# A change to a kernel

A Trainium2 kernel in raw Bass. Each change is traced through the code before it is run; then its result is given, and at the end why.

## The inputs

From the reference program:

~~~python
kernel_name = 'mk_pixart_seq_d1_seqx_r4_8f379d'
~~~

The reference program's inputs, by name, type and shape:

~~~text
x: float32 [8, 512, 256]
cond_1024: float32 [8, 256]
ctx_1024: float32 [8, 64, 256]
L0_xcond_ln_gamma: float32 [256]
L0_xcond_ln_beta: float32 [256]
L0_xcond_Wq: float32 [256, 256]
L0_xcond_Wk: float32 [256, 256]
L0_xcond_Wv: float32 [256, 256]
L0_xcond_router_W: float32 [768, 3]
L0_xcond_router_b: float32 [3]
L0_xcond_e_w1: float32 [3, 768, 512]
L0_xcond_e_b1: float32 [3, 512]
L0_xcond_e_w2: float32 [3, 512, 256]
L0_xcond_e_b2: float32 [3, 256]
L0_xcond_gate_w1: float32 [768, 256]
L0_xcond_gate_b1: float32 [256]
L0_xcond_gate_w2: float32 [256, 256]
L0_xcond_gate_b2: float32 [256]
L0_xcond_out_w: float32 [256, 256]
L0_xcond_out_b: float32 [256]
~~~

## The kernel

This version passes the check below. Parts that the changes do not touch are left out, as marked.

~~~python
from contextlib import ExitStack
import concourse.bass as bass
from concourse import mybir
F32 = mybir.dt.float32
F32R = mybir.dt.float32r
ALU = mybir.AluOpType
ACT = mybir.ActivationFunctionType
AX_X = mybir.AxisListType.X
PART = 128
LN_EPS = 1e-05
SPLIT_PASSES = ((0, 0), (0, 1), (1, 0))
HI, LO = 0, 1
def build(nc, x, cond, ctx, ln_gamma, ln_beta, Wq, Wk, Wv, router_W, router_b,
          e_w1, e_b1, e_w2, e_b2, gate_w1, gate_b1, gate_w2, gate_b2, out_w, out_b, out):
    B, T, H = x.shape
    NP = ctx.shape[1]
    E, _, R = e_w1.shape
    KC = H // PART
    NT = T // PART
    GB = H // PART
    EB = R // PART
    NB = GB + E * EB
    NCOL = NB * PART
    RP = 4
    TURN0 = 1
# ... lines 26 to 28 left out
    FIRST = [0] + [GB + EB * e for e in range(E)]
# ... lines 30 to 36 left out
    QUADS = 4
    QROWS = PART // QUADS
# ... lines 39 to 43 left out
    with es:
        def sb(name, shape, dt=F32):
            return es.enter_context(nc.sbuf_tensor(name, shape, dt))
        def sem(name):
            return es.enter_context(nc.semaphore(name))
        NJ = T // QROWS
        HRING = 3
        SC = NP + 2 * RP
# ... lines 52 to 54 left out
        VCOLS = [slice(0, ROUTER.stop)] + [slice(VGAP + c.start, VGAP + c.stop) for c in COLS[1:]]
        VDST = [COLS[0]] + VCOLS[1:]
        NROWS = NB + 4 * KC + E * KC + B * KC
# ... lines 58 to 60 left out
        cols = sb("cols", [PART, NROWS])
# ... lines 62 to 64 left out
        w2 = sb("w2", [PART, 2, E * EB, H], F32R)
        gw2 = sb("gw2", [PART, 2, GB, H], F32R)
        vw = sb("vw", [PART, 2, NCOL], F32R)
        nx = sb("nx", [PART, 2, 2, KC, T], F32R)
# ... lines 69 to 72 left out
        xn = sb("xn", [PART, NT, H])
# ... lines 74 to 83 left out
        xhat0 = quad[:, :, :].rearrange("p j c -> p (j c)").rearrange("p (t h) -> p t h", t=NT)
        quad_blocks = quad[:, :, :].rearrange("p j (k a) -> p k j a", k=KC)
        xq_blocks = xq[:, :, :].rearrange("p j (k a) -> p k j a", k=KC)
        warm = h[:, HRING - 1, LO, 0:2 * PART]
# ... lines 88 to 94 left out
        RK = 3 * KC
        router_rows = hf[0:RK, 0, PART:PART + E * PART]
        gw2_raw = hf[:, 1, :].rearrange("p (k n) -> p k n", k=GB)
        C_B1, C_GAMMA, C_BETA = 0, NB, NB + KC
        C_B2 = C_BETA + KC
# ... lines 100 to 102 left out
        wr = sb("wr", [PART, 3 * KC, RP])
        rb_bc = sb("rb_bc", [8, E])
        lb = sb("lb", [8, RP])
        lb_diag = sb("lb_diag", [8, B, RP])
        lb_bc = sb("lb_bc", [PART, B, RP])
# ... lines 108 to 113 stand in the diff
        lg = sb("lg", [QROWS, NJ, RP])
        lge = sb("lge", [QROWS, NJ, E])
        ph_pair = sb("ph_pair", [2 * QROWS, RP * NJ])
        ph, phT = ph_pair[0:QROWS, :], ph_pair[QROWS:2 * QROWS, :]
        ph_et = ph[:, 0:E * NJ].rearrange("p (e j) -> p j e", j=NJ)
        red_nx = sb("red_nx", [PART, E, NT])
        rg = sb("rg", [PART, KC, E - 1])
        CT = 32
# ... lines 122 to 125 left out
        prod = nxf[:, :, :].rearrange("p k n -> p (k n)").rearrange("p (t i c) -> p t i c", t=NT, i=KC)
        xn_parts = xn[:, :, :].rearrange("p t (i c) -> p t i c", i=KC)
        rdiff_dram = nc.dram_tensor("rdiff_dram", [E - 1, H], F32, kind="Internal").ap()
        xhat_dram = nc.dram_tensor("xhat_dram", [T, H], F32, kind="Internal").ap()
        prob_dram = nc.dram_tensor("prob_dram", [RP, T], F32, kind="Internal").ap()
        WORK = 5120 + 8
        gap = sb("gap", [PART, 8])
        raw = ExitStack()
        w1v = raw.enter_context(nc.sbuf_tensor("w1v", [PART, KC, VCOL], F32))
        vT = raw.enter_context(nc.sbuf_tensor("vT", [PART, KC, B * NP], F32))
        STAGES = 3
# ... lines 137 to 145 stand in the diff
        wqT = work[:, 4608:5120].rearrange("p (k n) -> p k n", k=KC)
        acc = work[:, 0:1024].rearrange("p (m t) -> p m t", m=KC)
        tg = work[:, 1024:2048].rearrange("p (m t) -> p m t", m=KC)
        tmp = work[:, 2048:3072].rearrange("p (m t) -> p m t", m=KC)
        p_bc = [work[:, 3072:3584], p_bc12[:, 0, :], p_bc12[:, 1, :]]
# ... lines 151 to 153 left out
        ow_in = work[:, 3072:3584].rearrange("p (k n) -> p k n", k=KC)
        ow_raw = work[:, 3584:4096].rearrange("p (k n) -> p k n", k=KC)
        ewT = work[:, 4096:5120].rearrange("p (k n) -> p k n", k=KC)
        raw.close()
        w1v_lo = sb("w1v_lo", [PART, KC, VCOL], F32R)
        vT_lo = sb("vT_lo", [PART, KC, B * NP], F32R)
# ... lines 160 to 163 left out
        HIGHS = KC * VGATE + KC * (B * NP - PART)
        assert HIGHS + H == WORK - 3584
# ... lines 166 to 168 left out
        VREST = KC * (B * NP - PART)
        w1v_hi = [work_hi[:, VREST:VREST + KC * VGATE].rearrange("p (k n) -> p k n", k=KC)] \
            + [stage_hi[:, i, :, :] for i in HI_STAGE[1:]]
        vT_hi = work_hi[:, 0:VREST].rearrange("p (k n) -> p k n", k=KC)
        VSPLITS = ("w1v1", "w1v3", "w1v2", "w1v0", "vT")
        VSPLIT = {n: i + 1 for i, n in enumerate(VSPLITS)}
        bank = [es.enter_context(nc.psum_tensor(f"bank{i}", [PART, 512], F32)) for i in range(8)]
        GT_BANK = (4, 6)
        PAIR_BANK = (7, 7, 7, 7)
        FIRST_PAIR_BANK = (4, 3, 7, 7)
        B2_BANK = 6
        ZBIAS_BANK = (2, 5, 7, 7)
        ZB, AB, MB = (0, 1, 2), (3, 4, 5), (6, 7)
        LAST_BANKS = (AB[2], MB[1], AB[0], AB[1])
        assert (2 * (NG * B - 1)) % 3 == 2
        s_x = sem("s_x")
        s_x1w, s_x1r = sem("s_x1w"), sem("s_x1r")
        s_xhw, s_xhr, s_turn, s_xq = (sem(n) for n in ("s_xhw", "s_xhr", "s_turn", "s_xq"))
        s_pw, s_pbc, s_phc = sem("s_pw"), sem("s_pbc"), sem("s_phc")
        s_rows, s_eb2, s_wk, s_wq, s_wv = (sem(n) for n in ("s_rows", "s_eb2", "s_wk", "s_wq", "s_wv"))
        s_ctx = [sem(f"s_ctx{n}") for n in range(2)]
# ... lines 190 to 195 left out
        s_prep = sem("s_prep")
        s_warm = sem("s_warm")
        s_pv = sem("s_pv")
        s_pa = sem("s_pa")
# ... lines 200 to 206 left out
        s_ewT, s_ehi, s_elo = sem("s_ewT"), sem("s_ehi"), sem("s_elo")
        s_owhi, s_owlo = sem("s_owhi"), sem("s_owlo")
        s_fold, s_fhi, s_flo = sem("s_fold"), sem("s_fhi"), sem("s_flo")
        s_ve, s_rstd, s_xhat = sem("s_ve"), sem("s_rstd"), sem("s_xhat")
        s_xT, s_nf, s_nhi, s_nlo = sem("s_xT"), sem("s_nf"), sem("s_nhi"), sem("s_nlo")
# ... lines 212 to 217 stand in the diff
        s_h = sem("s_h")
        s_hlo = sem("s_hlo")
        s_w2f = sem("s_w2f")
        s_w2 = sem("s_w2")
        s_acc = sem("s_acc")
# ... lines 223 to 229 left out
        staged = [("n", 0), ("c", 0), ("n", 1), ("c", 1), ("w2", 0), ("n", 2), ("c", 2), ("w2", 1),
                  ("n", 3), ("c", 3), ("w2", 2)]
# ... lines 232 to 318 left out
            steps += sums
            return steps
        def run_plan(steps, engine, b, j, when):
            for name, *args in plan(engine, b, j, when):
# ... lines 323 to 330 stand in the diff
            return (s_x1r, 16 * QUADS) if b == TURN0 else (s_xhr, 16 * QUADS * (b - TURN0))
        def quad_rows(v):
            if len(v.shape) == 2:
                return v.rearrange("(q k a) n -> k q a n", k=KC, a=QROWS)
            return v.rearrange("(q k a) -> k q a", k=KC, a=QROWS)
        def quad_cols(m):
            return m.rearrange("p (q k a) -> p k q a", k=KC, a=QROWS)
        small = {"gate_b1": (C_B1, gate_b1.rearrange("(r c) -> r c", c=PART)),
                 "e_b1": (C_B1 + GB, e_b1.rearrange("e (i c) -> (e i) c", c=PART)),
                 "gamma": (C_GAMMA, quad_rows(ln_gamma)),
                 "beta": (C_BETA, quad_rows(ln_beta)),
# ... lines 342 to 345 left out
        def load_router(eng):
            eng.dma_start(router_rows[0:KC, :].rearrange("k (q c) -> k q c", q=QUADS),
                          router_W[0:H, :].rearrange("(q k a) e -> k q (a e)", k=KC, a=QROWS)).then_inc(s_rows, 16)
# ... lines 349 to 361 left out
        def quad_view(tokens, q):
            cols = slice(q * (H // QUADS), (q + 1) * (H // QUADS))
# ... lines 364 to 368 left out
        def turn_x(eng, b):
# ... lines 370 to 372 left out
            written, turned = (s_x1w, s_x1r) if b == TURN0 else (s_xhw, s_xhr)
            eng.dma_start(xhat_dram.rearrange("(t p) h -> p t h", p=PART), xn[:, :, :]).then_inc(written, 16)
            if b == TURN0:
                eng.wait_ge(s_xT, 1)
            else:
                eng.wait_ge(s_turn, b - TURN0)
# ... lines 379 to 381 left out
            for q in range(QUADS):
                eng.dma_start(quad_of(quad, q), quad_view(xhat_dram, q)).then_inc(turned, 16)
        @blk.sync
        def _(sp):
# ... lines 386 to 391 stand in the diff
                    sp.wait_ge(s_rsum, (E - 1) * (b - STACK0))
                by_rows = "(p t) h -> p t h" if b < TURN0 else "(t p) h -> p t h"
                sp.dma_start(xn[:, :, :], x[b].rearrange(by_rows, p=PART)).then_inc(s_x, 16)
            def load_xq(b):
                if b >= 1:
                    sp.wait_ge(s_out, 16 * QUADS * b)
                for q in range(QUADS):
                    sp.dma_start(quad_of(xq, q), quad_view(x[b], q)).then_inc(s_xq, 16)
            def store_p(b):
                sp.wait_ge(s_ph, b + 1)
                if b >= 1:
                    sp.wait_ge(s_pbc, 32 * b)
                sp.dma_start(prob_dram.rearrange("e (j b) -> (e j) b", b=QROWS).rearrange("(g c) b -> c g b", c=QROWS),
                             phT[:, :].rearrange("c (g b) -> c g b", b=QROWS)).then_inc(s_pw, 16)
            def load_p(b):
                sp.wait_ge(s_pw, 16 * (b + 1))
                if b >= 1:
                    sp.wait_ge(s_comb, 2 * E * b)
                else:
                    sp.wait_ge(s_owq, KC)
                sp.dma_start(p_bc[0], prob_dram[0].partition_broadcast(PART)).then_inc(s_pbc, 16)
# ... lines 413 to 419 left out
            def load_w1v(g):
                sp.dma_start(w1v[:, :, VDST[g]], square(first_layer(g, 1))).then_inc(s_w1v[g], 16)
            def load_staged(kind, g):
                u = staged.index((kind, g))
                if u >= STAGES:
                    before, bg = staged[u - STAGES]
                    if before == "n":
                        sp.wait_ge(s_w1lo, bg + 1)
                    elif before == "c":
                        sp.wait_ge(s_zbc, bg + 1)
                    else:
                        sp.wait_ge(s_ewT, bg + 1)
# ... lines 432 to 437 left out
                if kind == "w2":
                    dst = stage[:, u % STAGES, :, :].rearrange("p k n -> p (k n)").rearrange(
                        "p (j c) -> p j c", c=H // QUADS)
                    for q in range(QUADS):
                        sp.dma_start(quad_of(dst, q), quad_view(e_w2[g], q)).then_inc(s_stage[u % STAGES], 16)
                    return
                sp.dma_start(stage[:, u % STAGES, :, 0:COUNT[g] * PART], square(first_layer(g, 2))).then_inc(s_stage[u % STAGES], 16)
            def load_vw(b, g):
                sp.wait_ge(s_plo, NG * (b // 2) + g + 1)
                sp.wait_ge(s_phi, NG * (b // 2) + g + 1)
                if b >= 1:
                    sp.wait_ge(s_z, NB * (b - 1) + FIRST[g] + COUNT[g])
                r = NP * (b % 2)
                for half in range(2):
                    sp.dma_start(vw[NP * half:NP * (half + 1), :, COLS[g]].bitcast(F32),
                                 vw_pair[r:r + NP, :, VDST[g]].bitcast(F32))\
                      .then_inc(s_dup[g], 16)
                if g == 0:
                    if b >= 1:
                        sp.wait_ge(s_lg, b)
                    for half in range(2):
                        sp.dma_start(vr[NP * half:NP * (half + 1), NP:SC].rearrange("p (a c) -> p a c", a=2).bitcast(F32),
                                     vw_pair[r:r + NP, :, ROUTER].bitcast(F32)).then_inc(s_vr, 16)
            ctx_rows = ctx.rearrange("b q h -> (b q) h")
            sp.dma_start(wk_raw, Wk.rearrange("(p k) n -> p k n", p=PART)).then_inc(s_wk, 16)
            sp.dma_start(wq_raw, Wq.rearrange("(p k) n -> p k n", p=PART)).then_inc(s_wq, 16)
            for n in range(2):
                sp.dma_start(ctx_raw[:, 2 * n:2 * n + 2, :],
# ... lines 466 to 471 stand in the diff
            load_w1v(1)
            load_staged("c", 0)
            load_staged("n", 1)
            load_w1v(2)
            load_staged("c", 1)
            load_staged("w2", 0)
# ... lines 478 to 483 left out
            load_staged("w2", 1)
# ... lines 485 to 493 left out
            def store(b):
                sp.wait_ge(s_o, KC * (b + 1))
                for q in range(QUADS):
                    sp.dma_start(quad_view(out[b], q), quad_of(xq, q)).then_inc(s_out, 16)
            def store_half(b, m):
                sp.wait_ge(s_o, KC * b + m + 1)
# ... lines 500 to 502 left out
            for b in range(B):
# ... lines 504 to 517 left out
                if b + 2 < B:
                    turn_x(sp, b + 2)
# ... lines 520 to 523 left out
                    load_vw(b + 1, 3)
                if more:
                    store_p(b + 1)
                if more and b != 1:
                    load_vw(b + 1, 3)
# ... lines 529 to 534 stand in the diff
            return h[:, s % HRING, part, :]
        last_w2 = nxf[:, 0, 0:H]
        @blk.tensor
        def _(pe):
            readers = {}
            def take(i, last_reader=None):
                if i in readers:
                    pe.wait_ge(*readers[i])
                readers[i] = last_reader
                return bank[i]
            def split_product(dst, pairs, first=True, last=True):
                n = len(pairs) * len(SPLIT_PASSES)
                i = 0
                for lhs, rhs in pairs:
                    for a, c in SPLIT_PASSES:
                        mm = pe.matmul(dst, lhs(a), rhs(c), start=first and i == 0, stop=last and i == n - 1)
                        i += 1
# ... lines 552 to 557 stand in the diff
                        mm = pe.transpose(dst[:, t:NT * PART:NT], xhat0[:, t, k * PART:(k + 1) * PART], ident[:, :])
                mm.then_inc(s_xT, 1)
            def scores(b):
                dst = take(MB[0], (s_lgq, b + 1))
                if b >= STACK0:
                    for part, ready in ((HI, s_nhi), (LO, s_nlo)):
                        for k in range(KC):
                            pe.wait_ge(ready, KC * b + k + 1)
                            mm = pe.matmul(dst[0:2 * NP, :], qk_pair[:, k, b - STACK0, :, :].rearrange("p a n -> p (a n)"),
                                           nx[:, b % 2, part, k, :], start=part == HI and k == 0,
                                           stop=part == LO and k == KC - 1, skip_group_check=True)
                    mm.then_inc(s_sc, 1)
                    return
                for k in range(KC):
                    pe.wait_ge(s_nhi, KC * b + k + 1)
                    for w in (HI, LO):
                        pe.matmul(dst[0:SC, :], qkr[:, w, k, b, :], nx[:, b % 2, HI, k, :], start=k == 0 and w == HI,
                                  stop=False, skip_group_check=True)
                for k in range(KC):
                    pe.wait_ge(s_nlo, KC * b + k + 1)
                    mm = pe.matmul(dst[0:SC, :], qkr[:, HI, k, b, :], nx[:, b % 2, LO, k, :], start=False, stop=False,
                                   skip_group_check=True)
                mm.then_inc(s_sc, 1)
# ... lines 581 to 585 left out
            def pair_product(pair, g):
# ... lines 587 to 592 left out
                if pair == 0:
                    for k in range(KC):
                        mm = pe.matmul(dst[:, 0:n], vT[:, k, 0:PART], w1v[:, k, VCOLS[g]],
                                       start=k == 0, stop=k == KC - 1)
                else:
# ... lines 598 to 604 left out
                    mm = split_product(dst[:, 0:n], [(lambda part, k=k: v[part][:, k, :],
                                                      lambda part, k=k: w[part][:, k, :]) for k in range(KC)])
                mm.then_inc(s_vwp, 1)
            def w2_fold(e):
# ... lines 609 to 613 left out
                for i in range(EB):
# ... lines 615 to 618 left out
                    if e == 0:
                        for k in range(KC):
                            mm = pe.matmul(to, ewT[:, k, rows], ow_raw[:, k, :], start=k == 0, stop=k == KC - 1)
                    else:
                        mm = split_product(to, [(lambda part, k=k: ew[part][:, k, rows],
                                                 lambda part, k=k: ow[part][:, k, :]) for k in range(KC)])
                    if i % 2 == 1:
                        mm.then_inc(s_fold, 1)
            def anchor_product(g):
# ... lines 628 to 630 left out
                for k in range(KC):
                    for c in range(COUNT[g]):
                        mm = pe.matmul(dst[c * CT:(c + 1) * CT, 0:PART], cond_cols[:, k, :],
                                       stage[:, i, k, c * PART:(c + 1) * PART], start=k == 0, stop=k == KC - 1,
                                       skip_group_check=True)
                mm.then_inc(s_zbc, 1)
            def anchor_turn(g):
                pe.wait_ge(s_zcp, g + 1)
                n = COUNT[g] * CT
                pe.transpose(bank[ZBIAS_BANK[g]][:, PART:PART + n], z_rows[0:n, :], ident[0:n, 0:n]).then_inc(s_zbt, 1)
            def b2_product():
                pe.wait_ge(s_owq, KC)
                pe.wait_ge(s_pv, PV["cols"])
                dst = take(B2_BANK, (s_b2o, 1))
                for m in range(KC):
                    for k in range(KC):
                        mm = pe.matmul(dst[:, m * E:(m + 1) * E], ow_raw[:, k, m * PART:(m + 1) * PART],
                                       cols[:, C_B2 + k * E:C_B2 + (k + 1) * E], start=k == 0, stop=k == KC - 1)
                mm.then_inc(s_b2p, 1)
            steps = {"sc": scores, "lg": logits, "vwp": pair_product,
                     "b2": b2_product, "fold": w2_fold, "zb": anchor_product, "zt": anchor_turn}
            done = 0
            def prep(name, mm):
                nonlocal done
# ... lines 655 to 665 stand in the diff
                    for k in range(KC):
                        mm = pe.transpose(dst[:, j * H + k:(j + 1) * H:KC], raw[:, k, j * PART:(j + 1) * PART], ident[:, :])
                prep(name, mm)
            def keep_busy(n):
                for _ in range(n):
                    pe.matmul(bank[7][:, 0:2 * PART], warm[:, 0:PART], warm, start=True, stop=True)
            pe.wait_ge(s_warm, 1)
            keep_busy(12)
            pe.wait_ge(s_pool0, 2)
            pe.wait_ge(s_wk, 16)
            turn("wkT", 0, (s_pv, PV["wkT"]), wk_raw)
            pe.wait_ge(s_wq, 16)
            turn("wqT", 1, (s_pa, PA["wqT"]), wq_raw)
# ... lines 679 to 690 stand in the diff
                                       quad_cols(wqT[:, k, :])[:, i, :, :], start=k == 0, stop=k == KC - 1)
                prep(f"gT{i}", mm)
            keep_busy(2)
            context(0)
            pe.wait_ge(s_pv, PV["wkT"])
            pe.wait_ge(s_pa, PA["wqT"])
            weight_product(0)
# ... lines 698 to 710 stand in the diff
            dst = take(5, (s_pv, PV["cols"]))
            pe.transpose(dst[:, 0:NROWS], rows, ident[0:NROWS, 0:NROWS])
            for e in range(E):
                mm = pe.transpose(dst[:, NROWS + e * RK:NROWS + (e + 1) * RK], router_rows[:, e:E * PART:E],
# ... lines 715 to 722 stand in the diff
            pe.wait_ge(s_pv, PV["cols"])
            pe.wait_ge(s_betas, 1)
            dst = take(5, (s_pv, PV["lb"]))
            for k in range(KC):
                pe.matmul(dst[0:B, 0:RP], cond_cols[:, k, 0:B], wr[:, 2 * KC + k, :], start=k == 0, stop=False)
            for k in range(KC):
                mm = pe.matmul(dst[0:B, 0:RP], betas[:, k, :], wr[:, k, :], start=False, stop=k == KC - 1)
            prep("lb", mm)
            pe.wait_ge(s_pv, PV["qk1"])
# ... lines 732 to 734 left out
            pe.wait_ge(s_pv, PV["lb"])
            prep("lb_bc", pe.matmul(take(5, (s_pv, PV["lb_bc"]))[:, 0:B * RP], ones8[:, :],
                                    lb_diag[:, :, :].rearrange("p b c -> p (b c)"), start=True, stop=True))
            pe.wait_ge(s_pa, PA["vT1"])
# ... lines 739 to 741 left out
            def first_layer_nx(s):
# ... lines 743 to 747 left out
                if j == 0:
                    pe.wait_ge(s_nlo, KC * (b + 1))
                    pe.wait_ge(s_nhi, KC * (b + 1))
# ... lines 751 to 753 left out
                block = slice(j * PART, (j + 1) * PART)
                split_product(dst, [(lambda part, k=k: w1n[:, part, k, block],
                                     lambda part, k=k: nx[:, b % 2, part, k, :]) for k in range(KC)], last=False)
            def first_layer_evidence(s):
# ... lines 758 to 763 left out
                for part in (HI, LO):
                    mm = pe.matmul(bank[ZB[s % 3]][:, :], vw[:, part, j * PART:(j + 1) * PART],
                                   wT[:, b % 2, :], start=False, stop=part == LO)
                mm.then_inc(s_z, 1)
            def second_half(s, m):
# ... lines 769 to 775 left out
                for i, (w, a) in enumerate(SPLIT_PASSES):
                    lhs = gw2[:, w, c, half] if g == 0 else w2[:, w, j - GB, half]
                    mm = pe.matmul(bank[place][:, :], lhs, h_tile(s, a), start=c == 0 and i == 0,
                                   stop=c == COUNT[g] - 1 and i == 2)
                return mm
            def second_layer(s):
# ... lines 782 to 791 left out
                for m in range(KC):
                    mm = second_half(s, m)
                    if m == 0 and c == COUNT[g] - 1:
                        mm.then_inc(s_acc, 1)
                if c == COUNT[g] - 1:
                    mm.then_inc(s_acc, 1)
                else:
                    mm.then_inc(s_w2, 1)
            def last_group():
                for p, place in enumerate(LAST_BANKS):
                    m, i = divmod(p, 2)
                    half = slice(m * PART, (m + 1) * PART)
                    tokens = slice(i * T // 2, (i + 1) * T // 2)
# ... lines 805 to 843 left out
        def _(act):
# ... lines 845 to 847 left out
            def nx_hi(b):
                if b == 1:
                    act.wait_ge(s_fold, 2 * E)
                for k in range(KC):
                    act.wait_ge(s_nf, KC * b + k + 1)
                    if b >= 2 and k == 0:
                        act.wait_ge(s_z, NB * (b - 1))
                    act.copy(nx[:, b % 2, HI, k, :], nxf[:, k, :]).then_inc(s_nhi, 1)
            def score_low(b):
                act.wait_ge(s_sc, b + 1)
                act.wait_ge(s_wT, b)
                act.copy(wfull[:, :], bank[MB[0]][NP:2 * NP, :]).then_inc(s_sclow, 1)
            def exp(b):
                act.wait_ge(s_d, b + 1)
                act.activation(soft[:, :], soft[:, :], ACT.Exp, scale=H ** -0.5).then_inc(s_e, 1)
            def w_hi(b):
# ... lines 864 to 866 left out
                act.copy(wT[0:NP, b % 2, :], wfull[:, :]).then_inc(s_whi, 1)
# ... lines 868 to 870 left out
            def pair_hi(pair, g):
# ... lines 872 to 877 left out
                act.copy(vw_pair[:, HI, VCOLS[g]], src[:, 0:VCOLS[g].stop - VCOLS[g].start]).then_inc(s_phi, 1)
            def out_hi():
                act.wait_ge(s_owq, KC)
                act.copy(ow[HI], ow_raw).then_inc(s_owhi, 1)
            def ew_hi(e):
                act.wait_ge(s_ewT, e + 1)
                act.copy(ew[HI], ewT).then_inc(s_ehi, 1)
            def fold_hi(e):
                for i in range(2):
                    act.wait_ge(s_fold, 2 * e + i + 1)
                    act.copy(w2[:, HI, e * EB + 2 * i:e * EB + 2 * i + 2, :].rearrange("p i h -> p (i h)"),
                             bank[MB[i]][:, :]).then_inc(s_fhi, 1)
            def gate_tanh(b):
# ... lines 891 to 894 left out
                for m in range(KC):
                    u = 2 * NG * b + m
                    act.wait_ge(s_acc, u + 1)
                    act.activation(tg[:, m, :], bank[AB[u % 3]][:, :], ACT.Tanh, scale=0.5,
                                   bias=gb2_half[:, m:m + 1]).then_inc(s_tg, 1)
            def gate_factor(b):
                for m in range(KC):
                    act.wait_ge(s_tg, KC * b + m + 1)
                    act.activation(tg[:, m, :], tg[:, m, :], ACT.Copy, bias=1.0).then_inc(s_gate, 1)
            def w1_hi(g):
                i, arrived = stage_of("n", g)
                act.wait_ge(*arrived)
                act.copy(w1n[:, HI, :, COLS[g]], stage[:, i, :, 0:COUNT[g] * PART]).then_inc(s_w1hi, 1)
            def v_hi(n):
                if n == NG:
                    act.copy(vT_hi, vT[:, :, PART:]).then_inc(s_vhi, 1)
# ... lines 911 to 913 left out
                else:
                    act.wait_ge(*{("n", 3): (s_w1lo, NG), ("c", 3): (s_zbc, NG), ("w2", 2): (s_ewT, E)}[
                        [p for i, p in enumerate(staged) if i % STAGES == HI_STAGE[n]][-1]])
                act.copy(w1v_hi[n], w1v[:, :, VCOLS[n]]).then_inc(s_vhi, 1)
            def z_copy(g):
# ... lines 919 to 922 left out
                act.copy(z_rows[0:n, :], bank[ZBIAS_BANK[g]][0:n, 0:PART]).then_inc(s_zcp, 1)
            def z_add(g):
                act.wait_ge(s_zbt, g + 1)
                z = bank[ZBIAS_BANK[g]][:, PART:PART + COUNT[g] * CT].rearrange("p (j c) -> p j c", c=CT)[:, :, 0:B]
                for c in range(COUNT[g]):
                    block = FIRST[g] + c
                    ins = act.activation(zb[:, block, :], z[:, c, :], ACT.Identity, bias=cols[:, C_B1 + block:C_B1 + block + 1])
                ins.then_inc(s_zb, 1)
            steps = {"z_copy": z_copy, "z_add": z_add, "v_hi": v_hi, "nx_hi": nx_hi, "score_low": score_low, "exp": exp, "w_hi": w_hi, "exp_router": exp_router,
                     "pair_hi": pair_hi, "fold_hi": fold_hi, "ew_hi": ew_hi, "out_hi": out_hi, "gate_tanh": gate_tanh, "gate_factor": gate_factor,
                     "w1_hi": w1_hi}
            def prep(name, dst, i):
                act.wait_ge(s_prep, PREP[name])
                act.copy(dst, bank[i][:, :]).then_inc(s_pa, 1)
            def keys_hi(i):
                act.wait_ge(s_prep, PREP[f"qk{i}"])
                src = bank[i][:, :].rearrange("p (b n) -> p b n", b=B)
# ... lines 940 to 964 stand in the diff
            pair_hi(0, 0)
            exp(0)
            pair_hi(0, 1)
            w1_hi(1)
            act.wait_ge(s_gw2, 16)
            for k in range(GB):
                act.copy(gw2[:, HI, k, :].rearrange("p (m q a) -> p m q a", m=KC, a=QROWS), quad_cols(gw2_raw[:, k, :]))\
# ... lines 972 to 976 left out
            for s in range(SLOTS):
# ... lines 978 to 987 left out
                act.activation(hf[:, s % 2, :], z, ACT.Silu, bias=zb[:, j, b:b + 1]).then_inc(s_h, 1)
                if HRING <= s < SLOTS - 1:
                    h_free(act, s - HRING)
                if s < SLOTS - 1:
                    act.activation(h_tile(s, HI), z, ACT.Silu, bias=zb[:, j, b:b + 1]).then_inc(s_h, 1)
# ... lines 993 to 999 left out
        def _(dve):
            chain = 0
            def link(ins):
                nonlocal chain
                chain += 1
                ins.then_inc(s_vc, 1)
                dve.wait_ge(s_vc, chain)
            def stats_of(b):
                dve.wait_ge(s_x, 16 * (b + 1))
                for t in range(NT):
                    ins = dve.bn_stats(stats[:, t, :], xn[:, t, :])
                link(ins)
                for t in range(NT):
                    ins = dve.bn_aggr(mv[:, t, :], stats[:, t, :])
                link(ins)
                if b >= 1:
                    dve.wait_ge(s_rstd, b)
                dve.tensor_scalar(ve[:, :], mv[:, :, 1], LN_EPS, None, ALU.add).then_inc(s_ve, 1)
            def normalise(b):
# ... lines 1019 to 1025 stand in the diff
                        dst = xhat0[:, t, :].rearrange("p (k q a) -> p k q a", k=KC, a=QROWS)
                    ins = dve.tensor_scalar(dst, src, mv[:, t, 0:1], rstd[:, t:t + 1], ALU.subtract, ALU.mult)
                ins.then_inc(s_xhat, 1)
            def affine(b, k, src):
                dve.tensor_scalar(nxf[:, k, :], src, cols[:, C_GAMMA + k:C_GAMMA + k + 1],
                                  cols[:, C_BETA + k:C_BETA + k + 1], ALU.mult, ALU.add).then_inc(s_nf, 1)
            def nx_full(b):
                dve.wait_ge(s_xT, b + 1)
                if b >= 1:
                    dve.wait_ge(s_nhi, KC * b)
                    dve.wait_ge(s_nlo, KC * b)
                for k in range(KC):
                    affine(b, k, bank[MB[k]][:, :])
            def x_turn(b):
                dve.wait_ge(*x_turned(b))
                dve.wait_ge(s_nhi, KC * b)
                dve.wait_ge(s_nlo, KC * b)
                dve.transpose(nxf_blocks, quad_blocks).then_inc(s_turn, 1)
                dve.wait_ge(s_turn, b - TURN0 + 1)
                for k in range(KC):
                    affine(b, k, nxf[:, k, :])
# ... lines 1047 to 1049 left out
            def nx_lo(b):
                if b >= 2:
                    dve.wait_ge(s_z, NB * (b - 1))
                for k in range(KC):
                    dve.wait_ge(s_nhi, KC * b + k + 1)
                    dve.tensor_tensor(nx[:, b % 2, LO, k, :], nxf[:, k, :],
                                      nx[:, b % 2, HI, k, :].bitcast(F32), ALU.subtract).then_inc(s_nlo, 1)
# ... lines 1057 to 1061 left out
            def score_max(b):
# ... lines 1063 to 1072 left out
                dve.tensor_tensor(soft_blocks, soft_blocks, over_last(whole_red[:, 0, :], QROWS),
                                  ALU.subtract).then_inc(s_d, 1)
# ... lines 1075 to 1082 left out
            def w_lo(b):
# ... lines 1084 to 1086 left out
                dve.tensor_tensor(wT[NP:PART, b % 2, :], wfull[:, :], wT[0:NP, b % 2, :].bitcast(F32),
                                  ALU.subtract).then_inc(s_wT, 1)
            def logit_turn(b):
                dve.wait_ge(s_lg, b + 1)
                dve.transpose(soft[0:QROWS, :], bank[MB[0]][NP:NP + QROWS, :]).then_inc(s_lgq, 1)
            def router_max(b):
# ... lines 1093 to 1102 left out
                dve.tensor_tensor(lg[:, :, 0:E], lg[:, :, 0:E], over_last(red3[:, 0, :], E),
                                  ALU.subtract).then_inc(s_d3, 1)
            def router_rows():
                for k in range(KC):
                    ins = dve.tensor_scalar(rg[:, k, :], wr[:, k, 1:E], wr[:, k, 0:1],
                                            cols[:, C_GAMMA + k:C_GAMMA + k + 1], ALU.subtract, ALU.mult)
                ins.then_inc(s_rg, 1)
            def router_sum(b, e):
                if e == 0:
                    dve.wait_ge(s_xhat, b + 1)
                    dve.wait_ge(s_rload, 16 * (E - 1))
                    dve.wait_ge(s_nhi, KC * b)
                done = (E - 1) * (b - STACK0) + e + 1
                for t in range(NT):
                    ins = dve.tensor_tensor_reduce(prod[:, t, :, :], xn_parts[:, t, :, :], rdiff[e], 1.0, 0.0, ALU.mult, ALU.add,
                                                   red_nx[:, e + 1, t:t + 1])
                ins.then_inc(s_rsum, 1)
                dve.wait_ge(s_rsum, done)
            def router_shift(b):
                for q in range(QUADS):
                    rows = slice(q * QROWS, (q + 1) * QROWS)
                    ins = dve.tensor_tensor(lg_nx[:, q:NJ:QUADS, :], red_nx[rows, :, :].rearrange("p e t -> p t e"),
# ... lines 1125 to 1136 left out
            def pair_lo(pair, g):
                dve.wait_ge(s_phi, NG * pair + g + 1)
                src = bank[(PAIR_BANK if pair else FIRST_PAIR_BANK)[g]]
                dve.tensor_tensor(vw_pair[:, LO, VCOLS[g]], src[:, 0:VCOLS[g].stop - VCOLS[g].start],
                                  vw_pair[:, HI, VCOLS[g]].bitcast(F32), ALU.subtract).then_inc(s_plo, 1)
# ... lines 1142 to 1148 left out
            def out_lo():
                dve.wait_ge(s_owhi, 1)
                dve.tensor_tensor(ow[LO], ow_raw, ow[HI].bitcast(F32), ALU.subtract).then_inc(s_owlo, 1)
            def ew_lo(e):
                dve.wait_ge(s_ehi, e)
                dve.tensor_tensor(ew[LO], ewT, ew[HI].bitcast(F32), ALU.subtract).then_inc(s_elo, 1)
            def fold_lo(e):
                for i in range(2):
                    dve.wait_ge(s_fhi, 2 * e + i + 1)
                    blocks = slice(e * EB + 2 * i, e * EB + 2 * i + 2)
                    dve.tensor_tensor(w2[:, LO, blocks, :].rearrange("p i h -> p (i h)"), bank[MB[i]][:, :],
                                      w2[:, HI, blocks, :].rearrange("p i h -> p (i h)").bitcast(F32),
                                      ALU.subtract).then_inc(s_flo, 1)
            def w1_lo(g):
                i, _ = stage_of("n", g)
                dve.wait_ge(s_w1hi, g + 1)
                dve.tensor_tensor(w1n[:, LO, :, COLS[g]], stage[:, i, :, 0:COUNT[g] * PART],
                                  w1n[:, HI, :, COLS[g]].bitcast(F32), ALU.subtract).then_inc(s_w1lo, 1)
# ... lines 1167 to 1179 left out
            def v_lo(n):
# ... lines 1181 to 1187 left out
                dve.tensor_tensor(lo, src, hi.bitcast(F32), ALU.subtract).then_inc(s_vlo, 1)
# ... lines 1189 to 1194 left out
            def prep(name, ins):
                nonlocal done
                done += 1
                assert PV[name] == done
                ins.then_inc(s_pv, 1)
            def prep_copy(name, dst, i, n=512):
                dve.wait_ge(s_prep, PREP[name])
                prep(name, dve.tensor_copy(dst, bank[i][:, 0:n]))
            def keys_lo(i):
                dve.wait_ge(s_pa, PA[f"qk{i}"])
                src = bank[i][:, :].rearrange("p (b n) -> p b n", b=B)
                dve.tensor_tensor(qkr[:, LO, i, :, 0:NP], src[:, 0:STACK0, :], qkr[:, HI, i, :, 0:NP].bitcast(F32), ALU.subtract)
                prep(f"qk{i}", dve.tensor_tensor(qk_pair[:, i, :, LO, :], src[:, STACK0:, :],
                                                 qk_pair[:, i, :, HI, :].bitcast(F32), ALU.subtract))
            def gate_lo():
                for k in range(GB):
                    dve.wait_ge(s_gwhi, k + 1)
                    hi, lo = (gw2[:, part, k, :].rearrange("p (m q a) -> p m q a", m=KC, a=QROWS) for part in (HI, LO))
                    dve.tensor_tensor(lo, quad_cols(gw2_raw[:, k, :]), hi.bitcast(F32), ALU.subtract)                       .then_inc(s_gwlo, 1)
            dve.memset(warm.bitcast(F32), 0.0).then_inc(s_warm, 1)
            dve.memset(ones8[:, :], 1.0)
            dve.memset(ph[:, :], 0.0)
            dve.memset(red_nx[:, 0, :], 0.0)
            dve.memset(cond_cols[:, :, B:B + STACK0], 0.0)
            dve.memset(cond_cols[:, :, 2 * B:], 0.0)
# ... lines 1220 to 1228 stand in the diff
            dve.tensor_copy(cols[:, :], bank[5][:, 0:NROWS])
# ... lines 1230 to 1241 stand in the diff
            dve.wait_ge(s_pool0, 2)
            prep("lb", dve.tensor_tensor(lb_diag[:, :, :], ident[0:8, 0:B].unsqueeze(2).broadcast_to([8, B, RP]),
                                         lb[:, :].unsqueeze(1).broadcast_to([8, B, RP]), ALU.mult))
            score_max(0)
            prep_copy("lb_bc", lb_bc[:, :, :].rearrange("p b c -> p (b c)"), 5, B * RP)
# ... lines 1247 to 1251 left out
            w1_lo(1)
# ... lines 1253 to 1255 left out
            def expert(b, g, m, dst, weight):
                u = 2 * (NG * b + g) + m
                dve.wait_ge(s_acc, u + 1)
                dve.scalar_tensor_tensor(dst[:, m, :], bank[AB[u % 3]][:, :], b2o[:, m, g - 1:g], weight,
                                         ALU.add, ALU.mult).then_inc(s_comb, 1)
# ... lines 1261 to 1287 left out
            def add_turned(m=None):
                dve.wait_ge(s_xq, 16 * QUADS * B)
                tokens = slice(0, NJ) if m is None else half_tokens(m)
                link(dve.tensor_tensor(xq[:, tokens, :], xq[:, tokens, :], quad[:, tokens, :], ALU.add))
            def last_expert():
                b = B - 1
                u = 2 * (NG * b + E)
                for p, place in enumerate(LAST_BANKS):
                    m, i = divmod(p, 2)
                    js = half_tokens(i)
                    tokens = slice(js.start * QROWS, js.stop * QROWS)
# ... lines 1299 to 1303 left out
                    ins = dve.tensor_tensor(xq_blocks[:, m, js, :], xq_blocks[:, m, js, :], quad_blocks[:, m, js, :],
# ... lines 1305 to 1307 left out
                    else:
                        ins.then_inc(s_o, 1)
# ... lines 1310 to 1352 left out
        def _(pool):
# ... lines 1354 to 1358 left out
            def residual(b):
                pool.wait_ge(s_yq, b + 1)
                pool.wait_ge(s_xq, 16 * QUADS * (b + 1))
                for m in range(KC):
                    tokens = half_tokens(m)
# ... lines 1364 to 1466 left out
~~~

## The check

Each version is built for the chip and then run in the instruction-level simulator with its race detector on. The run must end, and the outputs must be finite and agree with the reference within bounds. A version can fail by a data race, a semaphore race, a deadlock, NaN or inf, wrong values, a read of memory that it has not written, or a refusal by the build. The simulator fills memory that was never written with NaN and refuses most reads of bytes that still belong to an earlier tile. The race detector takes semaphore waits and drains, with what follows from them, as order. Queue order serves between TensorE's matmuls and transposes, except in the row-tile case below; on another engine it does not order a compute instruction's write after an earlier compute instruction's read, whatever the distance. It also counts as data races, when nothing orders them, two engines on one PSUM bank and 32-partition quadrant, reads included; two matmuls from different row tiles of one tiling mode into one bank and quadrant; and two Pool instructions in which different Q7 cores both read or both write the same 16 partitions, the cores being counted from each operand's start partition. A wait on an engine's compute instruction covers its earlier compute instructions. Most reads of SBUF or PSUM bytes last written under another tensor's name are refused, padding included.

## Change 1, to the kernel above

~~~diff
--- before.py
+++ after.py
@@ -108,6 +108,8 @@
         stats = sb("stats", [PART, NT, 6])
         mv = sb("mv", [PART, NT, 2])
         rstd = sb("rstd", [PART, NT])
+        shift = sb("shift", [PART, NT])
+        XHALF = NT // 2
         minus_half = sb("minus_half", [PART, NT])
         red3 = sb("red3", [QROWS, 4, NJ])
         upper_red = red3[:, 0:2, :]
@@ -137,9 +139,7 @@
         stage = raw.enter_context(nc.sbuf_tensor("stage", [PART, STAGES, KC, 512], F32))
         work = raw.enter_context(nc.sbuf_tensor("work", [PART, WORK], F32))
         ctx_raw = work[:, 0:1024].rearrange("p (t h) -> p t h", t=4)
-        pT = work[:, 1024:2048].rearrange("p (k n) -> p k n", k=KC)
         wkT = work[:, 2048:2560].rearrange("p (k n) -> p k n", k=KC)
-        gT = work[:, 2560:3072].rearrange("p (k n) -> p k n", k=KC)
         wv_raw = work[:, 3072:3584].rearrange("p (k n) -> p k n", k=KC)
         wq_raw = work[:, 3584:4096].rearrange("p (k n) -> p k n", k=KC)
         wk_raw = work[:, 4096:4608].rearrange("p (k n) -> p k n", k=KC)
@@ -212,6 +212,7 @@
         s_sc, s_d, s_e, s_wc, s_whi, s_wT = (sem(n) for n in ("s_sc", "s_d", "s_e", "s_wc", "s_whi", "s_wT"))
         s_vr, s_lg, s_lgq, s_d3, s_e3, s_ph = (sem(n) for n in ("s_vr", "s_lg", "s_lgq", "s_d3", "s_e3", "s_ph"))
         s_sclow = sem("s_sclow")
+        s_shift, s_xhalf = sem("s_shift"), sem("s_xhalf")
         s_betas, s_rg, s_rgw, s_rload = (sem(n) for n in ("s_betas", "s_rg", "s_rgw", "s_rload"))
         s_rsum = sem("s_rsum")
         s_z = sem("s_z")
@@ -323,8 +324,8 @@
                 steps[name](*args)
         PREP = {n: i + 1 for i, n in enumerate(
             ("wkT", "wqT", "pT0", "gT0", "pT1", "gT1", "qk0", "cols", "qk1", "vT0", "vT1", "lb", "lb_bc"))}
-        PV = {n: i + 1 for i, n in enumerate(("wkT", "pT0", "pT1", "cols", "qk0", "qk1", "lb", "lb_bc"))}
-        PA = {n: i + 1 for i, n in enumerate(("wqT", "pT0", "gT0", "pT1", "gT1", "qk0", "qk1", "vT0", "vT1"))}
+        PV = {n: i + 1 for i, n in enumerate(("wkT", "pT0", "gT0", "pT1", "gT1", "cols", "qk0", "wv", "qk1", "lb", "lb_bc"))}
+        PA = {n: i + 1 for i, n in enumerate(("wqT", "pT0", "gT0", "pT1", "gT1", "wv", "qk0", "qk1", "vT0", "vT1"))}
         def x_written(b):
             return (s_x1w, 16) if b == TURN0 else (s_xhw, 16 * (b - TURN0))
         def x_turned(b):
@@ -386,6 +387,7 @@
             def load_x(b):
                 if 1 <= b <= TURN0:
                     sp.wait_ge(s_xhat, b)
+                    sp.wait_ge(s_xhalf, 1)
                 elif b > TURN0:
                     sp.wait_ge(*x_written(b - 1))
                 if b > STACK0:
@@ -466,6 +468,7 @@
                              ctx_rows[n * B * NP // 2:(n + 1) * B * NP // 2, :].rearrange("(p t) h -> p t h", p=PART))\
                   .then_inc(s_ctx[n], 16)
             load_x(0)
+            sp.wait_ge(s_ctx[1], 16)
             sp.dma_start(wv_raw, square(Wv)).then_inc(s_wv, 16)
             load_w1v(0)
             load_staged("n", 0)
@@ -529,6 +532,9 @@
             for m in range(KC):
                 store_half(B - 1, m)
             sp.wait_ge(s_out, 16 * QUADS * (B + 1))
+        pT = [nx[:, 1, part, :, :] for part in (HI, LO)]
+        gT = [w2[:, part, 0:KC, :] for part in (HI, LO)]
+        wv = [w2[:, part, E * EB - KC:E * EB, :] for part in (HI, LO)]
         ow = [w2[:, part, E * EB - KC:E * EB, :] for part in (HI, LO)]
         ew = [nx[:, 1, part, :, :] for part in (HI, LO)]
         def h_tile(s, part):
@@ -552,6 +558,7 @@
                 return mm
             def x_transpose(b):
                 pe.wait_ge(s_xhat, b + 1)
+                pe.wait_ge(s_xhalf, 1)
                 for k in range(KC):
                     dst = take(MB[k], (s_nf, KC * b + k + 1))
                     for t in range(NT):
@@ -655,11 +662,6 @@
                 done += 1
                 assert PREP[name] == done
                 mm.then_inc(s_prep, 1)
-            def product(name, i, reader, lhs, rhs, n=B * NP, m=PART):
-                dst = take(i, reader)
-                for k in range(KC):
-                    mm = pe.matmul(dst[0:m, 0:n], lhs(k), rhs(k), start=k == 0, stop=k == KC - 1)
-                prep(name, mm)
             def turn(name, i, reader, raw):
                 dst = take(i, reader)
                 for j in range(KC):
@@ -679,12 +681,12 @@
             def context(n):
                 pe.wait_ge(s_ctx[n], 16)
                 for k in range(KC):
-                    dst = take(2 + k, (s_pa, PA[f"pT{n}"]) if k else (s_pv, PV[f"pT{n}"]))
+                    dst = take(2 + k, (s_pv, PV[f"pT{n}"]))
                     for t in range(2):
                         mm = pe.transpose(dst[:, t:2 * PART:2], ctx_raw[:, 2 * n + t, k * PART:(k + 1) * PART], ident[:, :])
                 prep(f"pT{n}", mm)
             def weight_product(i):
-                dst = take(GT_BANK[i], (s_pa, PA[f"gT{i}"]))
+                dst = take(GT_BANK[i], (s_pv, PV[f"gT{i}"]))
                 for j in range(KC):
                     for k in range(KC):
                         mm = pe.matmul(dst[:, j * PART:(j + 1) * PART], wkT[:, k, j * PART:(j + 1) * PART],
@@ -698,13 +700,22 @@
             context(1)
             weight_product(1)
             def keys(i):
-                product(f"qk{i}", i, (s_pv, PV[f"qk{i}"]),
-                        lambda j: gT[:, j, i * PART:(i + 1) * PART], lambda j: pT[:, j, :])
+                block = slice(i * PART, (i + 1) * PART)
+                dst = take(i, (s_pv, PV[f"qk{i}"]))
+                for j in range(KC):
+                    for part in (HI, LO):
+                        pe.matmul(dst[:, :], gT[part][:, j, block], pT[HI][:, j, :], start=j == 0 and part == HI, stop=False)
+                pe.wait_ge(s_pv, PV["pT1"])
+                for j in range(KC):
+                    mm = pe.matmul(dst[:, :], gT[HI][:, j, block], pT[LO][:, j, :], start=False, stop=j == KC - 1)
+                prep(f"qk{i}", mm)
             def values(j):
-                product(f"vT{j}", 2 + j, (s_pa, PA[f"vT{j}"]), lambda k: wv_raw[:, k, j * PART:(j + 1) * PART],
-                        lambda k: pT[:, k, :])
-            pe.wait_ge(s_pv, PV["pT1"])
+                block = slice(j * PART, (j + 1) * PART)
+                dst = take(2 + j, (s_pa, PA[f"vT{j}"]))
+                prep(f"vT{j}", split_product(dst[:, :], [(lambda part, k=k: wv[part][:, k, block],
+                                                          lambda part, k=k: pT[part][:, k, :]) for k in range(KC)]))
             pe.wait_ge(s_pa, PA["pT1"])
+            pe.wait_ge(s_pv, PV["gT0"])
             keys(0)
             pe.wait_ge(s_rows, 16 * ROW_LOADS)
             pe.wait_ge(s_eb2, 16 * KC)
@@ -715,8 +726,10 @@
                                   ident[0:RK, 0:RK])
             prep("cols", mm)
             pe.wait_ge(s_pa, PA["gT1"])
+            pe.wait_ge(s_pv, PV["gT1"])
             keys(1)
-            pe.wait_ge(s_wv, 16)
+            pe.wait_ge(s_pa, PA["wv"])
+            pe.wait_ge(s_pv, PV["wv"])
             values(0)
             x_transpose(0)
             values(1)
@@ -940,25 +953,43 @@
                 act.copy(qkr[:, HI, i, :, 0:NP], src[:, 0:STACK0, :])
                 act.copy(qk_pair[:, i, :, HI, :], src[:, STACK0:, :]).then_inc(s_pa, 1)
             prep("wqT", wqT.rearrange("p k n -> p (k n)"), 1)
-            def context_copy(n):
+            def context_hi(n):
                 act.wait_ge(s_prep, PREP[f"pT{n}"])
-                act.copy(pT[:, 1, n * 2 * PART:(n + 1) * 2 * PART], bank[3][:, 0:2 * PART]).then_inc(s_pa, 1)
-            def weight_copy(i):
+                for k in range(KC):
+                    ins = act.copy(pT[HI][:, k, n * 2 * PART:(n + 1) * 2 * PART], bank[2 + k][:, 0:2 * PART])
+                ins.then_inc(s_pa, 1)
+            def weight_hi(i):
                 act.wait_ge(s_prep, PREP[f"gT{i}"])
-                act.copy(gT[:, :, i * PART:(i + 1) * PART],
+                act.copy(gT[HI][:, :, i * PART:(i + 1) * PART],
                          bank[GT_BANK[i]][:, 0:H].rearrange("p (j c) -> p j c", j=KC)).then_inc(s_pa, 1)
-            context_copy(0)
-            weight_copy(0)
-            context_copy(1)
-            weight_copy(1)
+            def values_hi():
+                act.wait_ge(s_wv, 16)
+                act.copy(wv[HI], wv_raw).then_inc(s_pa, 1)
+            def normalise_rest():
+                act.wait_ge(s_shift, 1)
+                for t in range(XHALF, NT):
+                    ins = act.activation(xhat0[:, t, :].rearrange("p (k q a) -> p k q a", k=KC, a=QROWS), quad_cols(xn[:, t, :]),
+                                         ACT.Identity, bias=shift[:, t:t + 1], scale=rstd[:, t:t + 1])
+                ins.then_inc(s_xhalf, 1)
+            def nx_hi_turned():
+                act.wait_ge(s_xT, 1)
+                for k in range(KC):
+                    act.activation(nx[:, 0, HI, k, :], bank[MB[k]][:, :], ACT.Identity, bias=cols[:, C_BETA + k:C_BETA + k + 1],
+                                   scale=cols[:, C_GAMMA + k:C_GAMMA + k + 1]).then_inc(s_nhi, 1)
+            context_hi(0)
+            weight_hi(0)
+            context_hi(1)
+            weight_hi(1)
+            values_hi()
             keys_hi(0)
             keys_hi(1)
+            normalise_rest()
             w1_hi(0)
             act.wait_ge(s_pv, PV["cols"])
             act.copy(betas[:, :, STACK0:], cols[:, C_BETA:C_BETA + KC].unsqueeze(2).broadcast_to([PART, KC, B - STACK0]))
             act.copy(cond_cols[:, :, 0:B], cols[:, C_COND:C_COND + B * KC].rearrange("p (b k) -> p k b", k=KC))\
                .then_inc(s_betas, 1)
-            nx_hi(0)
+            nx_hi_turned()
             prep("vT0", vT[:, 0, :], 2)
             prep("vT1", vT[:, 1, :], 3)
             z_copy(0)
@@ -1019,7 +1050,9 @@
                 dve.wait_ge(s_rstd, b + 1)
                 if b == 1:
                     dve.wait_ge(s_xT, 1)
-                for t in range(NT):
+                if b < TURN0:
+                    dve.scalar_tensor_tensor(shift[:, :], mv[:, :, 0], -1.0, rstd[:, :], ALU.mult, ALU.mult).then_inc(s_shift, 1)
+                for t in range(XHALF if b < TURN0 else NT):
                     src, dst = xn[:, t, :], xn[:, t, :]
                     if b < TURN0:
                         src = quad_cols(src)
@@ -1220,9 +1253,25 @@
             dve.memset(vr[:, :].bitcast(F32), 0.0)
             link(dve.memset(lb[:, :], 0.0))
             prep_copy("wkT", wkT.rearrange("p k n -> p (k n)"), 0)
-            for n in range(2):
-                dve.wait_ge(s_prep, PREP[f"pT{n}"])
-                prep(f"pT{n}", dve.tensor_copy(pT[:, 0, n * 2 * PART:(n + 1) * 2 * PART], bank[2][:, 0:2 * PART]))
+            def context_lo(n):
+                dve.wait_ge(s_pa, PA[f"pT{n}"])
+                tokens = slice(n * 2 * PART, (n + 1) * 2 * PART)
+                for k in range(KC):
+                    ins = dve.tensor_tensor(pT[LO][:, k, tokens], bank[2 + k][:, 0:2 * PART], pT[HI][:, k, tokens].bitcast(F32),
+                                            ALU.subtract)
+                prep(f"pT{n}", ins)
+            def weight_lo(i):
+                dve.wait_ge(s_pa, PA[f"gT{i}"])
+                block = slice(i * PART, (i + 1) * PART)
+                prep(f"gT{i}", dve.tensor_tensor(gT[LO][:, :, block], bank[GT_BANK[i]][:, 0:H].rearrange("p (j c) -> p j c", j=KC),
+                                                 gT[HI][:, :, block].bitcast(F32), ALU.subtract))
+            def values_lo():
+                dve.wait_ge(s_pa, PA["wv"])
+                prep("wv", dve.tensor_tensor(wv[LO], wv_raw, wv[HI].bitcast(F32), ALU.subtract))
+            context_lo(0)
+            weight_lo(0)
+            context_lo(1)
+            weight_lo(1)
             stats_of(0)
             dve.wait_ge(s_prep, PREP["cols"])
             dve.wait_ge(s_pool0, 3)
@@ -1230,12 +1279,13 @@
             prep("cols", dve.tensor_copy(wr[:, :, 0:E],
                                          bank[5][:, NROWS:NROWS + E * RK].rearrange("p (e k) -> p k e", k=RK)))
             keys_lo(0)
+            values_lo()
             normalise(0)
             keys_lo(1)
-            w1_lo(0)
             dve.wait_ge(s_pv, PV["cols"])
             nx_full(0)
             nx_lo(0)
+            w1_lo(0)
             dve.wait_ge(s_wr, 16)
             dve.wait_ge(s_prep, PREP["lb"])
             link(dve.tensor_tensor(lb[:, 0:E], bank[5][0:8, 0:E], rb_bc[:, :], ALU.add))
~~~

### Trace

1. Hunks in order.
- `shift` [PART, NT] and `XHALF = 2` are added.
- `pT` and `gT` leave `work`.
- Semaphores `s_shift` and `s_xhalf` are added.
- `PV` and `PA` are renumbered.
- `load_x` waits for `s_xhalf`, and the `Wv` load waits for `s_ctx[1]`.
- `pT` becomes `nx[:, 1, part]`, `gT` becomes `w2[:, part, 0:KC]`, and `wv` becomes the last KC blocks of `w2`.
- PE: `x_transpose` waits for `s_xhalf`; the readers in `context` and `weight_product` change; `keys` and `values` become split products; new waits appear.
- ACT: `context_hi`, `weight_hi`, `values_hi`, `normalise_rest`, and `nx_hi_turned` in place of `nx_hi(0)` (banks 6 and 7).
- DVE: `shift`, a halved `normalise(0)`, `context_lo`, `weight_lo`, `values_lo`, and `w1_lo(0)` moved later.

2. Shapes. The printed slices `work[:, 0:1024]` as (m t), and 512-wide banks for B*NP and T, give KC=2, H=256, T=512, NT=4. `pT[part]` is [128, 2, 512] and `gT[part]` is [128, 2, 256], which fit `nx` and `w2`. `shift` adds 16 bytes per partition before padding, so no space sum is called for.

3. Do the counts agree with program order?
- DVE preps run wkT, pT0, gT0, pT1, gT1, cols, qk0, wv, qk1, lb, lb_bc. That is `PV`.
- ACT preps run wqT, pT0, gT0, pT1, gT1, wv, qk0, qk1, vT0, vT1. That is `PA`.
- PE order matches the unchanged `PREP`.

The DVE assertion `assert PV[name] == done` holds.

4. Is the context split ordered? `context_hi(0)` waits `s_prep` 3, reads banks 2 and 3 and increments `s_pa` to 2. `context_lo(0)` waits `s_pa` 2 before it reads the same banks, so ACT and DVE do not meet there. PE's next `take` of banks 2 and 3 waits for PV pT0, which follows both reads. For n=1 the values are `s_prep` 5, `s_pa` 4 and PV 4, with the same shape. `weight_hi` and `weight_lo` chain in the same way on banks 4 and 6.

5. `keys(0)` reads `gT` block 0 in both parts and `pT[HI]`. PA pT1 (4) covers gT0 high (3), and PV gT0 (3) covers the low part. Before `pT[LO]` stands `pe.wait_ge(s_pv, PV["pT1"])`. `keys(1)` waits for PA gT1 and PV gT1. `values` waits for both `wv` counts. All operands are F32R and start/stop occur once per bank group, so this closes.

6. Could `wv` or `pT` be overwritten too soon by `ow` or `ew`? `out_hi` and `ew_hi` are planned steps on ACT. The printed sequence has `prep("vT1", ...)` at the end of the preparation, and it waits for PE's `values(1)`. The exact position of the later plan steps is left out, so this rests on order that is not printed, and no fault shows.

7. Deadlock? SP's `Wv` load needs only the context DMA. ACT's `values_hi` needs `s_wv`; DVE's `values_lo` needs ACT; `normalise(0)` then gives `s_shift`. ACT reaches `normalise_rest` after `keys_hi(1)`, which needs PE `keys(1)`. That needs gT1 and earlier items, none of which depends on `s_shift`. `x_transpose(0)` needs `s_xhat` and `s_xhalf`, both reachable. No cycle shows.

8. `normalise_rest` reads `shift`, `rstd` and `xn` for t = 2, 3. `s_shift` is raised after DVE's `wait_ge(s_rstd, 1)`, so both `rstd` and `shift` are complete. The arithmetic is x*rstd + (−mean*rstd), which is right. ACT writes xhat0 t = 2, 3 and DVE t = 0, 1, which are disjoint. Is the next `xn` load or `rstd` write ordered after ACT? `load_x(1)` waits `s_xhalf` 1, and `stats_of(1)` waits on that load before `s_ve` rises. PE waits for both halves before transposing. Closed.

9. `nx_hi_turned` on ACT:
`act.wait_ge(s_xT, 1)`, then for k = 0, 1 `act.activation(nx[:, 0, HI, k, :], bank[MB[k]][:, :], ...)`.
`MB = (6, 7)`, so ACT reads all 128 partitions of bank 6, then of bank 7. Scale and bias come from `cols`, ordered by the `s_pv` wait just before. What does DVE do? `nx_full(0)` runs `dve.wait_ge(s_xT, b + 1)`, which is `s_xT` 1, skips the `b >= 1` waits, and calls `affine(0, k, bank[MB[k]][:, :])`. That reads all 128 partitions of banks 6 and 7 too.

10. Does anything order these two reads?
- ACT to DVE: DVE's last wait on ACT before `nx_full(0)` is `s_pa` qk1 in `keys_lo(1)`, raised by `keys_hi(1)`, which precedes `nx_hi_turned`. `s_xT` carries ACT's `s_xhalf`, also earlier. The `s_nhi` increments are first awaited by DVE in `nx_lo(0)`, after both `affine` calls.
- DVE to ACT: ACT waits for PV cols, earlier than `nx_full(0)`, and for `s_xT`, which carries `s_xhat` from `normalise(0)`. The `s_nf` increments of `affine` are not awaited; the removed `nx_hi(0)` had `act.wait_ge(s_nf, KC * b + k + 1)` and read `nxf` rather than PSUM.

So both engines are released by the same `s_xT` increment onto bank 6, with no edge between them; bank 7 is the same for k = 1. The Trainium skill's PSUM page says any two different engines on one bank and quadrant collide, ScalarE read with VectorE read included, and that the chip does not arbitrate. The check counts this as a data race.

11. Remaining places.
- Is PE's reuse of banks 6 and 7 safe from ACT's read? `scores(0)` waits `s_nhi` 1 before its first write to bank 6, as well as the recorded `s_nf`, so bank 6 closes. Bank 7's next user also recorded `s_nf` only; which wait precedes it is partly in left-out lines.
- `nx_lo(0)` waits for `s_nhi` and subtracts ACT's rounded value from DVE's `nxf`. Both compute gamma*x+beta in fp32, so any small rounding difference is carried by LO.
- Moving `w1_lo(0)` after `nx_lo(0)` delays `s_w1lo` but creates no visible cycle.

12. Weighing. The operand splits, counts and half normalisation close. The unordered ACT and DVE reads of banks 6 and 7 after the common `s_xT` wait do not; no semaphore path separates them on any schedule. The possible bank 7 reuse hazard comes later and is only a possibility. The forecast is a data race by PSUM bank conflict, met at the first batch's `nx_hi_turned` against `nx_full(0)`.

Verdict before the run: it fails with a data race (chance of passing: 4 in 100).

### Result

The version failed with a data race.

~~~text
PsumBankConflict: PSUM bank conflict (core 0): Activation READ(bank6) and the earlier DVE READ(bank6) both use PSUM bank 6, partitions 0-31, and nothing orders them: the earlier instruction is DVE instruction #35 and engine Activation is only synchronized with DVE instructions through #32.
Prior Instruction I-3774 : DVE TensorScalarPtr wait:S[s_xT]>=1 out=[dt.float32@nxf_set:[[1024, 128], [1, 512]]] in=[dt.float32@bank6_set:[[512, 128], [1, 512]], dt.float32@cols_set+14:[[44, 128], [1, 1]], dt.float32@cols_set+16:[[44, 128], [1, 1]]] op0=AluOpType.mult reverse0=False op1=AluOpType.add reverse1=False apply_transpose=False is_tensor_scalar_addr=False is_scalar_tensor_tensor=False is_tensor_tensor_scan=False negate_second_output=False  update:S[s_nf]++1
Current Instruction I-2870 : ACT Activation wait:S[s_xT]>=1 out=[dt.float32r@nx_set:[[4096, 128], [1, 512]]] in=[dt.float32@bank6_set:[[512, 128], [1, 512]], dt.float32@cols_set+16:[[44, 128], [1, 1]], dt.float32@cols_set+14:[[44, 128], [1, 1]], 0] func=ActivationFunctionType.Identity  update:S[s_nhi]++1
~~~

## Trying a fix

Steps 9 and 10 found this: the Activation instruction I-2870 of `nx_hi_turned` and the DVE TensorScalarPtr I-3774 (DVE #35) of `nx_full(0)` both read bank 6 after `s_xT` >= 1, with Activation synchronized only through DVE #32. Making DVE wait for `s_nhi` also orders the bank releases by `s_nf`; `nx_lo` then needs its own wait for `s_nf` before reading `nxf`.

~~~diff
--- before.py
+++ after.py
@@ -1069,4 +1069,6 @@
                     dve.wait_ge(s_nlo, KC * b)
                 for k in range(KC):
+                    if b == 0:
+                        dve.wait_ge(s_nhi, k + 1)
                     affine(b, k, bank[MB[k]][:, :])
             def x_turn(b):
@@ -1086,4 +1088,5 @@
                 for k in range(KC):
                     dve.wait_ge(s_nhi, KC * b + k + 1)
+                    dve.wait_ge(s_nf, KC * b + k + 1)
                     dve.tensor_tensor(nx[:, b % 2, LO, k, :], nxf[:, k, :],
                                       nx[:, b % 2, HI, k, :].bitcast(F32), ALU.subtract).then_inc(s_nlo, 1)
~~~

ACT now finishes each bank before DVE reads it, and the `s_nf` that releases banks 6 and 7 follows both reads. The wait in `nx_lo` restores the order from `affine` to the read of `nxf`, which the old `nx_hi(0)` supplied through ACT. ACT needs only `s_xT` and earlier work, so no cycle is expected. No count or space changes. The left-out plan steps that reuse `w2`, `nx` and `work` remain the main risk. Chance of passing: 82 in 100.

The patched version passed the check.

The run confirms that no race is left at the two reads or behind them in the simulator; the patched version was not run on a chip. The patch cures the fault. It gives up the overlap of the two reads of one bank: DVE takes each bank only after ACT, while ACT may still read bank 7 as DVE reads bank 6. ACT still reads PSUM directly, as the change intended. Neither wait was tested alone. The words "then needs" above put the cause of the second wait in the wrong place: change 1 itself already left `nx_lo(0)` without a wait that covers `affine`, because `nx_hi_turned` does not wait for `s_nf`. The message does not report this, so the run does not show whether the check needs that wait. The left-out plan steps, which the forecast named as the main risk, met no fault.

## Why change 1 failed

The check counts two engines on one PSUM bank and 32-partition quadrant as a data race when nothing orders them, reads included; a common wait on the producer orders neither engine against the other. Before the change, ACT's `nx_hi(0)` read SBUF `nxf` after `act.wait_ge(s_nf, KC * b + k + 1)`, so only DVE read the two banks. That wait also put DVE's `affine` before the `s_nhi` increment on which `nx_lo(0)` waits.

The Trainium skill's PSUM page agrees with the rule: ScalarE and VectorE reads of one bank and quadrant collide, and colliding reads mostly return wrong data. A chip would be harmed whenever the reads overlap, which the common release makes likely (not run).

The trace in hindsight. The forecast was right, by the true cause. Steps 9 and 10 decided it, and they hold.

The message names only bank 6; the bank 7 pair in step 10 follows from the same lines and was not reported. Step 11's doubt about bank 7's next user rested on left-out lines, and the result leaves it open for the failing version. In the patched version DVE's read of each bank follows ACT's, so the recorded `s_nf` covers both. Step 11 also looked at `nx_lo(0)` only for rounding, and passed over the order from `affine` to its read of `nxf`, which the change had removed. Step 6 also rested on unprinted order; the patched version keeps those overlays and met no fault in the simulator.

To carry over. When an engine's input moves from an SBUF copy to the PSUM bank that the copy was made from, list every access to that bank and quadrant by another engine, reads included, and find an order between each and the new read, by a direct wait or a chain of waits; a shared wait on the producer orders neither. Check also which other orders the old wait on the copy carried.
